# A change to a kernel

A Trainium2 kernel in raw Bass. Each change is traced through the code before it is run; then its result is given, and at the end why.

## The inputs

From the reference program:

~~~python
kernel_name = 'mk_gnn_resnorm_d4_gnn_r8_1c951b'
~~~

The reference program's inputs, by name, type and shape:

~~~text
x: float32 [12500, 32]
src: int32 [400000]
dst: int32 [400000]
edge_attr_3: float32 [400000, 3]
edge_weight: float32 [400000]
L0_gnn_W: float32 [32, 32]
L0_gnn_b: float32 [32]
L1_gnn_w: float32 [4, 32, 32]
L1_gnn_fc_w: float32 [1, 64]
L1_gnn_fc_b: float32 [1]
L1_gnn_bias: float32 [32]
L3_gnn_w1: float32 [1, 64]
L3_gnn_b1: float32 [64]
L3_gnn_w2: float32 [64, 384]
L3_gnn_b2: float32 [384]
~~~

## The kernel

This version passes the check below. Parts that the changes do not touch are left out, as marked.

~~~python
from contextlib import ExitStack, contextmanager
from math import pi, sqrt
import concourse.bass as bass
from concourse import mybir
F32 = mybir.dt.float32
I32 = mybir.dt.int32
U16 = mybir.dt.uint16
BF16 = mybir.dt.bfloat16
F16 = mybir.dt.float16
ALU = mybir.AluOpType
ACT = mybir.ActivationFunctionType
AX = mybir.AxisListType
P = 128
# ... lines 14 to 23 left out
GROUP = P * PER
# ... lines 25 to 42 left out
BATCH = 7
LOT = 14
QUAD = P // F
MUL = 8
# ... lines 47 to 50 left out
WIDE = 512
BLOCKS = -(-NODES // WIDE)
BINS_PER_BLOCK = WIDE // P
STRIP = 16
STRIPS_A_TURN = 4
STRIPS = STRIPS_A_TURN * -(-(EDGES // P + BLOCKS * BINS - 1 + BLOCKS * (STRIP - 1)) // (STRIP * STRIPS_A_TURN))
STRIP_TURNS = STRIPS // STRIPS_A_TURN
LOT_TILES = STRIP // 2
# ... lines 59 to 64 left out
    def sem(name):
        made.append(nc.alloc_semaphore(name))
        return made[-1]
    k.sem = sem
# ... lines 69 to 86 left out
    def wait(self, n=None):
# ... lines 88 to 97 left out
    return engine.bass.Fori(first, end, engines=[engine.engine], head_slot={engine.engine: 0})
# ... lines 99 to 108 left out
def setup(nc, k):
    with stage(nc, k) as ctx:
# ... lines 111 to 117 left out
        def _(pool):
# ... lines 119 to 124 left out
            pool.memset(k.ones[:], 1.0).then_inc(made, 1)
# ... lines 126 to 162 left out
def pack_edges(nc, k, q):
    CHUNKS = 5
    CHUNK = COLS // CHUNKS
    SIGNED = 52
    COMPARED = BINS + 1 - SIGNED
    with stage(nc, k) as ctx:
# ... lines 169 to 243 left out
        def _(pe):
            pe.wait_ge(order_found, 1)
            pe.matmul(in_order[:, 0:1], k.ones[:], ends[:, 3:4], start=True, stop=True).then_inc(order_summed, 1)
# ... lines 247 to 302 left out
    def sb(n, shape, dt=F32):
        return ctx.enter_context(nc.sbuf_tensor(f"{name}_{n}", shape, dt))
# ... lines 305 to 307 left out
    q.count, q.total, q.start, q.first = (sb(n, [P, BINS]) for n in ("count", "total", "start", "first"))
# ... lines 309 to 320 left out
def count_bins(act, k, q, steps, first=0, end=BINS + 1):
    with loop(act, first, end) as b:
        act.sem_clear(steps)
        act.activation(q.mine[:].bitcast(BF16), q.bins[:], ACT.Sign, bias=k.half_less[:, bass.ds(b, 1)],
# ... lines 325 to 331 left out
def sum_counts(pe, k, q, sums, summed):
    pe.matmul(sums[:, 0, 0:BINS], k.ones[:], q.count[:], start=True, stop=True)
    pe.matmul(sums[:, 1, 0:BINS], k.before[:], q.count[:], start=True, stop=True).then_inc(summed, 1)
def make_table(dve, s, k, q, sums, name):
    piece = GROUP // PIECES[name]
    one = k.ones[:, 0:1].broadcast_to([P, BINS])
# ... lines 338 to 411 left out
def place_bin(dve, s, k, q, b):
    mark_bin(dve, s, q, k.iota[:, bass.ds(b, 1)])
    rank_bin(dve, s, k.ones[:, 0:1], q, q.first[:, bass.ds(b, 1)])
# ... lines 415 to 518 left out
DEEP = 8
RING = 16
# ... lines 521 to 542 left out
def weighted_sum(nc, k, table, q):
    width = F + 1
    with stage(nc, k) as ctx:
        def sb(n, shape, count):
            return [ctx.enter_context(nc.sbuf_tensor(f"weighted_{n}{s}", shape, F32)) for s in range(count)]
        def sem(n, count):
            return [k.sem(f"weighted_{n}{s}") for s in range(count)]
# ... lines 550 to 553 left out
        hot = sb("hot", [P, PER, P], DEEP)
# ... lines 555 to 570 left out
        ones_set = k.sem("weighted_ones_set")
# ... lines 572 to 625 left out
        def _(dve):
# ... lines 627 to 637 left out
            def select(i, s, again):
# ... lines 639 to 649 left out
                dve.tensor_tensor(hot[b][:], spread(iota, 1, PER), spread(local, 2, P),
                                  ALU.is_equal).then_inc(hot_ready[b], 1)
            def one_turn(i, again, n=RING, place=None, ranks=RANKS):
                for s in range(n):
                    select(i, s, again)
                    if place is not None and s < ranks * SLOTS:
# ... lines 656 to 658 left out
                        elif step == 1:
                            rank_bin(dve, sort, iota[:, 1:2], q, q.first[:, bass.ds(at, 1)])
                        elif step == SLOTS - 1:
# ... lines 662 to 689 left out
        def _(pe):
            pe.wait_ge(zeroed, 1)
            open_sums(pe, total, zeros)
            def one_turn(i, n=RING):
                for s in range(n):
# ... lines 695 to 699 left out
                    for j in range(PER):
                        last = pe.matmul(total[:].rearrange("p n c -> p (n c)")[
                                             :, bass.ds(at[s % SLOTS * HALVES + j // COLUMNS], width)],
                                         hot[b][:, j, :], message[b][:, j, :], start=False, stop=False)
# ... lines 704 to 714 left out
        def _(act):
            def weigh(i, s, again):
# ... lines 717 to 720 left out
                for j in range(PER):
                    last = act.activation(message[b][:, j, 0:F], far[s][:, j, :], ACT.Copy,
                                          scale=rows[s][:, j, 2:3])
# ... lines 724 to 731 left out
            def count(b):
                act.sem_clear(count_steps)
                act.activation(q.mine[:].bitcast(BF16), q.bins[:], ACT.Sign, bias=k.half_less[:, bass.ds(b, 1)],
# ... lines 735 to 756 left out
def cut_tiles(nc, k):
    BATCH_COLS, LOOKED = 6, 2 * BINS + 1
    BATCHES = TILE_COLS // BATCH_COLS
    with stage(nc, k) as ctx:
        def sb(n, shape, dt=F32):
            return ctx.enter_context(nc.sbuf_tensor(f"cut_{n}", shape, dt))
        by_block = sb("by_block", [BINS, BLOCKS])
        cell = sb("cell", [BLOCKS, BINS])
        total, ends, start, last, crossed, upto = (
            sb(n, [BLOCKS, BINS]) for n in ("total", "ends", "start", "last", "crossed", "upto"))
# ... lines 767 to 776 left out
        turned, before, summed, based = (
            ctx.enter_context(nc.psum_tensor(f"cut_{n}", [P, 512], F32)) for n in ("turned", "before", "summed", "based"))
# ... lines 779 to 797 left out
        def _(dve):
# ... lines 799 to 804 left out
            s.step(dve.tensor_copy(cell[:], turned[0:BLOCKS, 0:BINS]))
# ... lines 806 to 808 left out
            one = k.ones[0:BLOCKS, 0:1].broadcast_to([BLOCKS, BINS])
# ... lines 810 to 880 left out
            s.step(dve.tensor_scalar(listed_block[:], block_of[:], float(WIDE), None, ALU.mult))
            s.step(dve.tensor_scalar(k.tile_source[:], bin_of[:], float(P), None, ALU.mult))
            s.step(dve.tensor_scalar(k.tile_destination[:], block_of[:], float(WIDE), None, ALU.mult))
# ... lines 884 to 886 left out
        def _(pe):
            pe.wait_ge(gathered, 1)
            pe.transpose(turned[0:BLOCKS, 0:BINS], by_block[:], k.ident[0:BINS, 0:BINS]).then_inc(in_rows, 1)
# ... lines 890 to 892 left out
            pe.matmul(summed[0:BLOCKS, 0:BINS], k.ones[0:BLOCKS, 0:BLOCKS], cell[:], start=True, stop=True
# ... lines 894 to 912 left out
def fill_tiles(nc, k, listed):
    CHUNK = 4
    CHUNKS = TILE_COLS // CHUNK
    LISTED_TILES = STRIP_TURNS * STRIP
    with stage(nc, k) as ctx:
# ... lines 918 to 920 left out
        turned = [ctx.enter_context(nc.psum_tensor(f"tile_turned{c}", [P, CHUNK, P], F32)) for c in range(2)]
# ... lines 922 to 931 left out
                pool.indirect_dma_start(
                    ends[:, c].rearrange("p e w -> p (e w)"), None, windows_of_edges,
                    bass.IndirectOffsetOnAxis(ap=k.tile_window[:, c:c + 1], axis=0)).then_inc(gathered, 16)
        @block.vector
        def _(dve):
            dve.wait_ge(gathered, 16 * TILE_COLS)
            for n in range(CHUNKS):
                dve.tensor_tensor(ends[:, cut(n), :, 1], ends[:, cut(n), :, 1],
                                  spread(k.tile_destination[:, cut(n)], 2, P), ALU.subtract
                                  ).then_inc(destination_ready, 1)
                dve.tensor_tensor(source[:, cut(n), :], ends[:, cut(n), :, 0],
                                  spread(k.tile_source[:, cut(n)], 2, P), ALU.subtract).then_inc(source_ready, 1)
        @block.tensor
        def _(pe):
            for n in range(CHUNKS):
                pe.wait_ge(destination_ready, n + 1)
                if n >= 2:
                    pe.wait_ge(copied, n - 1)
                for c in range(CHUNK):
                    last = pe.transpose(turned[n % 2][:, c, :], ends[:, n * CHUNK + c, :, 1], k.ident[:])
                last.then_inc(in_psum, 1)
        @block.scalar
        def _(act):
            for n in range(CHUNKS):
                act.wait_ge(in_psum, n + 1)
                act.copy(destination[:, :, cut(n)], turned[n % 2][:].rearrange("e c p -> e p c")).then_inc(copied, 1)
        @block.sync
        def _(sp):
            for n in range(2):
                for half in range(2):
                    s = 2 * n + half
                    sp.dma_start(
                        listed[(2 + n) * QUARTER:(2 + n) * QUARTER + 1, half * LISTED_TILES:(half + 1) * LISTED_TILES
                               ].rearrange("a (i j) -> a i j", j=STRIP),
                        k.tile_bin_dram[0:STRIPS * STRIP].rearrange("(a i s j) -> a s i j", a=1, s=STRIPS_A_TURN, j=STRIP)[
                            :, s]).then_inc(listed_in, 16)
                sp.dma_start(
                    listed[(2 + n) * QUARTER:(2 + n) * QUARTER + 1, 2 * LISTED_TILES:2 * LISTED_TILES + 2 * STRIP_TURNS
                           ].rearrange("a (i s) -> a i s", s=2),
                    k.tile_block_dram[0:STRIPS * STRIP].rearrange("(a i s j) -> a i s j", a=1, s=STRIPS_A_TURN, j=STRIP)[
                        :, :, 2 * n:2 * n + 2, 0], allow_slow_non_contiguous=True).then_inc(listed_in, 16)
            sp.wait_ge(source_ready, CHUNKS)
            sp.dma_start(k.tile_src_dram.rearrange("(p c e) -> p c e", p=P, e=P), source[:]).then_inc(stored, 16)
            sp.wait_ge(copied, CHUNKS)
            sp.dma_start(k.tile_dst_dram.rearrange("s e j -> e s j"),
                         destination[:].rearrange("e p (r j) -> e (p r) j", j=STRIP)).then_inc(stored, 16)
            sp.wait_ge(stored, 32)
            sp.wait_ge(listed_in, 16 * 6)
    k.bins_of_strip = [listed[(2 + s // 2) * QUARTER:(2 + s // 2) * QUARTER + 1,
                              s % 2 * LISTED_TILES:(s % 2 + 1) * LISTED_TILES] for s in range(STRIPS_A_TURN)]
    k.block_of_strip = [listed[(2 + n) * QUARTER:(2 + n) * QUARTER + 1,
                               2 * LISTED_TILES:2 * LISTED_TILES + 2 * STRIP_TURNS] for n in range(2)]
def hop_sum(nc, k, number):
    LOTS = 2 * STRIPS_A_TURN
    HOTS, TURNED, ROWS, SUMS = 2, 4, 2, 4
    BANK_TILES = LOT_TILES // 2
    with nc.sbuf_tensor(f"hop_{number}_sums", [PARTS * F, BLOCKS * WIDE], F32) as sums:
        with stage(nc, k) as ctx:
            def sb(n, shape, dt, count):
                return [ctx.enter_context(nc.sbuf_tensor(f"hop_{number}_{n}{q}", shape, dt)) for q in range(count)]
            def sem(n, count):
                return [k.sem(f"hop_{number}_{n}{q}") for q in range(count)]
            parts = sb("parts", [P, BINS, PARTS * F], BF16, 1)[0]
            line = sb("line", [P, STRIP * P], BF16, STRIPS_A_TURN)
            nodes = sb("nodes", [P, STRIP], F32, STRIPS_A_TURN)
            hots = sb("hots", [P, HOTS, LOT_TILES, WIDE], BF16, 1)[0]
            hot = [hots[:, q] for q in range(HOTS)]
            rest = hots[:].rearrange("p q j n -> p (q j n)").bitcast(F32)[:, 0:BINS * F].rearrange(
                "p (b f) -> p b f", f=F)
            overlay = k.place_i[:].bitcast(BF16)
            turned = [overlay[:, q * LOT_TILES * P:(q + 1) * LOT_TILES * P] for q in range(TURNED)]
            first = TURNED * LOT_TILES * P
            row = [overlay[:, first + q * LOT_TILES * PARTS * F:first + (q + 1) * LOT_TILES * PARTS * F].rearrange(
                "p (j w) -> p j w", w=PARTS * F) for q in range(ROWS)]
            wide_iota = sb("wide_iota", [P, WIDE], F16, 1)[0]
            node = sb("node", [P, 1], F32, 1)[0]
            rows_ps = [ctx.enter_context(nc.psum_tensor(f"hop_{number}_rows_ps{q}", [P, 2, 512], F32)) for q in range(2)]
            sums_ps = [ctx.enter_context(nc.psum_tensor(f"hop_{number}_sums_ps{q}", [P, 512], F32)) for q in range(SUMS)]
            strip_in, nodes_in = sem("strip_in", STRIPS_A_TURN), sem("nodes_in", STRIPS_A_TURN)
            turned_ready, hot_ready, rows_ready, rows_copied, lot_summed = (
# ... lines 1012 to 1021 stand in the diff
                    engine.wait_ge(of[lot % LOTS], i + 1 + lot // LOTS)
                elif not first:
                    engine.wait_ge(of[lot % LOTS], i)
            def wait_strip(engine, of, i, s, first):
                if s >= 0:
                    engine.wait_ge(of[s], i + 1)
                elif not first:
                    engine.wait_ge(of[s % STRIPS_A_TURN], i)
            @block.gpsimd
            def _(pool):
                pool.iota(node[:], pattern=[[1, 1]], base=0, channel_multiplier=1,
                          allow_small_or_imprecise_dtypes=True).then_inc(numbered, 1)
                pool.iota(wide_iota[:], pattern=[[1, WIDE]], base=0, channel_multiplier=0,
                          allow_small_or_imprecise_dtypes=True).then_inc(numbered, 1)
            @block.sync
            def _(sp):
                def one_turn(i, first):
                    for s in range(STRIPS_A_TURN):
# ... lines 1040 to 1045 stand in the diff
                        sp.dma_start(nodes[s][:].unsqueeze(1), k.tile_dst_dram[bass.ds(strip, 1), :, :].rearrange(
                            "s e j -> e s j")).then_inc(nodes_in[s], 16)
                one_turn(0, True)
                with loop(sp, 1, STRIP_TURNS) as i:
                    one_turn(i, False)
            @block.vector
            def _(dve):
                steps = Steps(dve, own)
                part = [parts[:, :, n * F:(n + 1) * F] for n in range(PARTS)]
                steps.step(dve.tensor_copy(part[0], k.hop_rows[:]))
                steps.wait()
                steps.step(dve.tensor_tensor(rest, k.hop_rows[:], part[0], ALU.subtract))
                steps.wait()
                steps.step(dve.tensor_copy(part[1], rest))
                steps.wait()
                steps.step(dve.tensor_tensor(part[2], rest, part[1], ALU.subtract))
                steps.wait()
                dve.sem_inc(split, 1)
                steps.step(dve.memset(sums[:], 0.0))
                steps.wait()
                dve.wait_ge(numbered, 2)
                def turn_sources(i, lot, first):
# ... lines 1068 to 1075 stand in the diff
                def mark_destinations(i, lot, first):
                    s, half = lot // 2, lot % 2
# ... lines 1078 to 1084 stand in the diff
                    last.then_inc(hot_ready[lot], 1)
                def add_strip(i, s, at):
                    dve.wait_ge(lot_summed[2 * s + 1], i + 1)
                    block_sums = sums[:, bass.ds(at, WIDE)]
                    dve.tensor_tensor(block_sums, block_sums, sums_ps[s % SUMS][0:PARTS * F, :], ALU.add
                                      ).then_inc(strip_added[s], 1)
                def blocks(i, n):
                    return values(nc, mybir.EngineType.DVE, k.block_of_strip[n], i * 2, 2, (BLOCKS - 1) * WIDE)
                def added(i, s):
                    dve.wait_ge(strip_added[s], i + 1)
                def one_lot(i, lot, first, last):
                    if lot + 2 < LOTS:
                        turn_sources(i, lot + 2, first)
                    elif not last:
                        turn_sources(i + 1, lot + 2 - LOTS, False)
                    mark_destinations(i, lot, first)
                def one_turn(i, first, last):
                    at = (None, None) if first else blocks(i - 1, 1)
                    at += blocks(i, 0)
                    for s in range(STRIPS_A_TURN):
                        one_lot(i, 2 * s, first, last)
                        if s >= 2:
                            if s > 2:
                                added(i, s - 3)
                            elif not first:
                                added(i - 1, STRIPS_A_TURN - 1)
                            add_strip(i, s - 2, at[s])
                        elif not first:
                            added(i - 1, s + 1)
                            add_strip(i - 1, s + 2, at[s])
                        one_lot(i, 2 * s + 1, first, last)
                turn_sources(0, 0, True)
                turn_sources(0, 1, True)
                turns(dve, STRIP_TURNS, one_turn)
                i = STRIP_TURNS - 1
                at = blocks(i, 1)
                for s in range(2, STRIPS_A_TURN):
                    added(i, s - 1)
                    add_strip(i, s, at[s - 2])
                added(i, STRIPS_A_TURN - 1)
            @block.tensor
            def _(pe):
                pe.wait_ge(split, 1)
                table = parts[:].rearrange("p b w -> p (b w)")
                def gather(i, lot, at, first):
                    wait_lot(pe, turned_ready, i, lot, first)
                    wait_lot(pe, rows_copied, i, lot - 2, first)
                    for j in range(LOT_TILES):
                        last = pe.matmul(
                            rows_ps[lot % 2][:, j // BANK_TILES, j % BANK_TILES * PARTS * F:(j % BANK_TILES + 1) * PARTS * F],
                            turned[lot % TURNED][:, j * P:(j + 1) * P],
                            table[:, bass.ds(at[j], PARTS * F)], start=True, stop=True)
                    last.then_inc(rows_ready[lot % LOTS], 1)
                def add_up(i, lot, first):
# ... lines 1139 to 1144 stand in the diff
                        last = pe.matmul(sums_ps[s % SUMS][0:PARTS * F, :], row[lot % ROWS][:, j, :], hot[lot % HOTS][:, j, :],
                                         start=(half == 0 and j == 0), stop=(half == 1 and j == LOT_TILES - 1))
                    last.then_inc(lot_summed[lot], 1)
                def bins(i, s, half):
                    return values(nc, mybir.EngineType.PE, k.bins_of_strip[s], i * STRIP + half * LOT_TILES, LOT_TILES,
                                  (BINS - 1) * PARTS * F)
                def one_turn(i, first, last):
                    for lot in range(LOTS):
                        if lot + 1 < LOTS:
                            gather(i, lot + 1, bins(i, (lot + 1) // 2, (lot + 1) % 2), first)
                        elif not last:
                            gather(i + 1, 0, bins(i + 1, 0, 0), False)
                        add_up(i, lot, first)
                gather(0, 0, bins(0, 0, 0), True)
                turns(pe, STRIP_TURNS, one_turn)
# ... lines 1160 to 1188 stand in the diff
            chosen = ctx.enter_context(nc.sbuf_tensor(f"hop_{number}_chosen", [PARTS * F, F], F32))
            chosen_ready, summed, own = (k.sem(f"hop_{number}_{n}") for n in ("chosen_ready", "summed", "own"))
            block = ctx.enter_context(nc.Block())
            @block.vector
            def _(dve):
                s = Steps(dve, own)
                s.step(dve.tensor_tensor(chosen[:], k.ident[0:PARTS * F, 0:F], k.ident[0:PARTS * F, F:2 * F], ALU.add))
                s.wait()
                dve.tensor_tensor(chosen[:], chosen[:], k.ident[0:PARTS * F, 2 * F:3 * F], ALU.add
                                  ).then_inc(chosen_ready, 1)
                dve.wait_ge(summed, 1)
                rows = k.hop_rows[:].rearrange("p b f -> p (b f)")
                s.step(dve.tensor_tensor(rows, rows, total[:].rearrange("p n c -> p (n c)")[:, 0:BINS * F], ALU.add))
                s.wait()
            @block.tensor
            def _(pe):
                pe.wait_ge(chosen_ready, 1)
                for b in range(BINS):
                    last = pe.matmul(total[:, b * F // 512, b * F % 512:b * F % 512 + F],
                                     sums[:, b * P:(b + 1) * P], chosen[:], start=True, stop=True)
                last.then_inc(summed, 1)
def push_rows(nc, k):
    with stage(nc, k) as ctx:
        def sb(n, shape, count, dt=F32):
            return [ctx.enter_context(nc.sbuf_tensor(f"push_{n}{s}", shape, dt)) for s in range(count)]
        def sem(n, count):
            return [k.sem(f"push_{n}{s}") for s in range(count)]
        def nth(i, s):
            return i * (RING // SLOTS) + s // SLOTS
        place = sb("place", [P, PER], RING)
        moved = sb("moved", [P, PER], RING)
        index = sb("index", [P, PER], RING, I32)
        row = sb("row", [P, PER, FAR], RING)
        line = sb("line", [P, GROUP], SLOTS)
        bin_hot = sb("bin_hot", [P, PER, BINS], SLOTS, BF16)
        src_bin = sb("src_bin", [P, GROUPS * PER], 1)[0]
        blank = sb("blank", [P, P], 1, BF16)[0]
        unit = sb("unit", [P, 1], 1, BF16)[0]
        turned = sb("turned", [P, P, PER], SLOTS)
        off_centre = sb("off_centre", [P, GROUPS * PER], 1)[0]
        trash, node = sb("trash", [P, RING, PER], 1)[0], sb("node", [P, 1], 1)[0]
        near = ctx.enter_context(nc.psum_tensor("push_near", [P, SLOTS, 512], F32))
        node_ps = ctx.enter_context(nc.psum_tensor("push_node", [P, 512], F32))[:, 0:1]
        cells = ctx.enter_context(nc.psum_tensor("push_cells", [P, 512], F32))
        place_in, index_ready, row_ready, written = (sem(n, RING) for n in (
            "place_in", "index_ready", "row_ready", "written"))
        line_in, turned_ready, near_ready, near_copied, bins_marked, bins_counted = (sem(n, SLOTS) for n in (
            "line_in", "turned_ready", "near_ready", "near_copied", "bins_marked", "bins_counted"))
        dst_ready = sem("dst_ready", RING)
        units_set, cells_closed, cells_kept = (sem(n, 1)[0] for n in ("units_set", "cells_closed", "cells_kept"))
        numbered, cleared, begun, place_begun, own = (sem(n, 1)[0] for n in (
            "numbered", "cleared", "begun", "place_begun", "vector_steps"))
        block = ctx.enter_context(nc.Block())
        entry = k.entry["by_dst"]
        @block.sync
        def _(sp):
            def one_turn(i, again, n=RING):
                sp.sem_clear(place_begun)
                for s in range(n):
                    b = s % SLOTS
                    if b == 0:
                        at = numbers(nc, mybir.EngineType.SP, entry[0], i, s, EDGES)
                    if again:
                        sp.wait_ge(index_ready[s], i)
                        sp.sem_inc(place_begun, 1)
                    for h in range(HALVES):
                        sp.dma_start(place[s][:, h * COLUMNS:(h + 1) * COLUMNS],
                                     k.place_dram[bass.ds(at[b * HALVES + h], PIECE)].rearrange(
                                         "(p j) -> p j", p=P)).then_inc(place_in[s], 16)
            all_turns(sp, one_turn)
        @block.gpsimd
        def _(pool):
            pool.iota(trash[:], pattern=[[GROUP, RING], [1, PER]], base=TRASH, channel_multiplier=PER,
                      allow_small_or_imprecise_dtypes=True).then_inc(numbered, 1)
            pool.iota(node[:], pattern=[[1, 1]], base=0, channel_multiplier=1,
                      allow_small_or_imprecise_dtypes=True).then_inc(numbered, 1)
            def one_turn(i, again, n=RING):
                pool.sem_clear(begun)
                for s in range(n):
                    pool.wait_ge(index_ready[s], i + 1)
# ... lines 1269 to 1280 left out
        def _(dve):
# ... lines 1282 to 1292 left out
            steps.step(dve.tensor_copy(node_ps, node[:]))
# ... lines 1294 to 1299 left out
            def one_turn(i, again, n=RING):
                steps.restart()
                for s in range(n):
# ... lines 1303 to 1308 left out
                    dve.tensor_tensor(turned[b][:].rearrange("n p j -> n (p j)"), line[b][:],
                                      node_ps.broadcast_to([P, GROUP]), ALU.is_equal).then_inc(turned_ready[b], 1)
# ... lines 1311 to 1330 left out
        def _(pe):
            pe.wait_ge(units_set, 2)
            pe.matmul(cells[:, 0:P], blank[:], blank[:], start=True, stop=False)
            def one_turn(i, again, n=RING):
                for s in range(n):
# ... lines 1336 to 1338 left out
                    pe.wait_ge(turned_ready[b], nth(i, s) + 1)
                    if again or s >= SLOTS:
                        pe.wait_ge(near_copied[b], nth(i, s))
                    for j in range(PER):
                        last = pe.matmul(near[:, b, j * FAR:(j + 1) * FAR], turned[b][:, :, j],
# ... lines 1344 to 1355 left out
        def _(act):
            def load_line(i, s, again):
                b = s % SLOTS
                if again or s >= SLOTS:
                    act.wait_ge(turned_ready[b], nth(i, s))
                act.dma_start(line[b][:].unsqueeze(1), k.local_dram[
# ... lines 1362 to 1365 left out
            def one_turn(i, first, n=RING):
                for s in range(n):
# ... lines 1368 to 1371 left out
                    elif n == RING:
# ... lines 1373 to 1386 left out
def project_parts(nc, k, ctx, name, memory, source, depth, weights, width, finish):
    BATCHES = BINS // BATCH
    def sem(n):
        return k.sem(f"{name}_{n}")
    staged = [ctx.enter_context(nc.sbuf_tensor(f"{name}_staged{c}", [P, BATCH, depth], F32)) for c in range(2)]
    turned = [ctx.enter_context(nc.sbuf_tensor(f"{name}_turned{c}", [depth, BATCH, P], F32)) for c in range(2)]
# ... lines 1393 to 1408 left out
    def tensor(pe):
# ... lines 1410 to 1415 left out
        for n in range(BATCHES):
# ... lines 1417 to 1419 left out
            for b in range(BATCH):
                last = pe.matmul(out[n % 2][:, b * width:(b + 1) * width], turned[n % 2][:, b, :], weights,
                                 start=True, stop=True)
            last.then_inc(multiplied, 1)
    def scalar(act):
        for n in range(BATCHES):
            act.wait_ge(rows_turned, n + 1)
            act.copy(turned[n % 2][:].rearrange("f b p -> f (b p)"),
# ... lines 1428 to 1432 left out
def project_quads(nc, k, ctx, name, memory, rows, weights, width, finish, stage_rows=None):
    LOTS = BINS // LOT
    def sem(n):
        return k.sem(f"{name}_{n}")
    turned = [ctx.enter_context(nc.sbuf_tensor(f"{name}_turned{c}", [P, 512], F32)) for c in range(2)]
    turned_ps, out = memory
    rows_ready, rows_turned, copied, multiplied, finished = (
        sem(n) for n in ("rows_ready", "rows_turned", "copied", "multiplied", "finished"))
    own = sem("steps")
    quads = [(q * P, q * QUAD, min(QUAD, LOT - q * QUAD)) for q in range(-(-LOT // QUAD))]
    def vector(dve):
# ... lines 1444 to 1447 left out
        dve.sem_inc(rows_ready, 1)
        for n in range(LOTS):
# ... lines 1450 to 1453 left out
    def tensor(pe):
# ... lines 1455 to 1460 left out
        pe.wait_ge(rows_ready, 1)
        turn_rows(0)
        for n in range(LOTS):
            if n + 1 < LOTS:
# ... lines 1465 to 1468 left out
            for at, first, bins in quads:
                last = pe.matmul(out[n % 2][:, first * width:(first + bins) * width],
                                 turned[n % 2][0:bins * F, at:at + P], weights[0:bins * F, 0:bins * width],
                                 start=True, stop=True)
            last.then_inc(multiplied, 1)
    def scalar(act):
        for n in range(LOTS):
            act.wait_ge(rows_turned, n + 1)
            whole, _, bins = quads[-1]
            act.copy(turned[n % 2][:, 0:whole], turned_ps[n % 2][:, 0:whole]).then_inc(copied, 1)
            act.copy(turned[n % 2][0:bins * F, whole:whole + P],
# ... lines 1480 to 1494 left out
def normalize_parts(nc, k, ctx, name, before=None, after=None):
# ... lines 1496 to 1525 left out
    def scalar(act):
        act.wait_ge(variance_ready, 1)
        act.activation(mean[:], spread_of[:], ACT.Sqrt, bias=k.eps[:], scale=1.0 / F).then_inc(deviation_ready, 1)
    return vector, scalar, ready
def normalize(nc, k, name, before=None, after=None, store=()):
# ... lines 1531 to 1549 left out
def first_update_parts(nc, k, ctx):
# ... lines 1551 to 1561 left out
    def after(dve, s):
        s.step(dve.tensor_copy(k.degree[:], sums[:, :, F]))
        s.step(dve.tensor_copy(k.far_rows[:, :, 0:F], k.x[:]))
        for half in range(2):
            s.step(dve.tensor_tensor(k.scorer_parts[:], k.w1_by_f[:],
                                     spread(k.fc[:, half * F:(half + 1) * F], 1, HEADS), ALU.mult))
            s.wait()
            for q in range(QUAD):
                own = slice(q * F, (q + 1) * F)
                at = (2 * q + half) * HEADS
# ... lines 1572 to 1576 left out
        lot = slice(n * LOT, (n + 1) * LOT)
# ... lines 1578 to 1595 left out
def bound_parts(nc, k, ctx):
# ... lines 1597 to 1600 left out
    turned = ctx.enter_context(nc.psum_tensor("extremes_turned", [P, 512], F32))
# ... lines 1602 to 1604 left out
    def vector(dve):
# ... lines 1606 to 1614 left out
        s.step(dve.tensor_reduce(extreme[:], turned[0:2 * HEADS, 0:P], AX.X, ALU.max))
# ... lines 1616 to 1630 left out
    def tensor(pe):
        pe.wait_ge(found, 1)
        pe.transpose(turned[0:2 * HEADS, 0:P], extremes[:], k.ident[:]).then_inc(in_rows, 1)
# ... lines 1634 to 1637 left out
def attend(nc, k):
# ... lines 1639 to 1641 left out
    with stage(nc, k) as ctx:
        def sb(n, shape, dt, count):
            return [ctx.enter_context(nc.sbuf_tensor(f"att_{n}{s}", shape, dt)) for s in range(count)]
        def sem(n, count):
            return [k.sem(f"att_{n}{s}") for s in range(count)]
# ... lines 1647 to 1672 left out
        hot, absent = sb("hot", [P, PER, P], F32, 2), sb("absent", [P, PER, P], F32, 2)
# ... lines 1674 to 1704 left out
        CHUNK = 448
# ... lines 1706 to 1723 left out
        def general_vector(dve):
# ... lines 1725 to 1730 left out
            def select(i, s):
# ... lines 1732 to 1738 left out
                own_steps.step(dve.tensor_tensor(hot[c][:], spread(k.iota[:], 1, PER),
# ... lines 1740 to 1825 left out
        def general_tensor(pe):
# ... lines 1827 to 1829 left out
            def turn_hot(i, s):
# ... lines 1831 to 1834 left out
                for j in range(PER):
                    last = pe.transpose(hot_ps[:, j * P:(j + 1) * P], hot[c][:, j, :], k.ident[:])
# ... lines 1837 to 1855 left out
            def sum_nodes(i, s):
# ... lines 1857 to 1859 left out
                for j in range(PER):
                    last = pe.matmul(part[c][:, 0:HEADS * W], hot[c][:, j, :], message[c][:, j, :],
# ... lines 1862 to 1873 left out
        def general_scalar(act):
            def hide(i, s):
                c = s % 2
                act.wait_ge(hot_ready[c], turn(i, s, 2))
                act.activation(absent[c][:], hot[c][:], ACT.Copy, bias=-BIG, scale=BIG).then_inc(absent_ready[c], 1)
# ... lines 1879 to 2155 left out
def after_hops(nc, k):
# ... lines 2157 to 2161 left out
    with nc.sbuf_tensor("rows_of_conv", [P, BINS, CONV], F32) as table:
# ... lines 2163 to 2169 left out
def radial_weights(nc, k):
# ... lines 2171 to 2177 left out
    with stage(nc, k) as ctx:
# ... lines 2179 to 2181 left out
        def _(dve):
# ... lines 2183 to 2190 left out
            for out, of, scale in (
# ... lines 2192 to 2197 left out
                s.step(dve.tensor_scalar(out, of, scale, None, ALU.mult))
# ... lines 2199 to 2202 left out
def convolve(nc, k):
    with stage(nc, k) as ctx:
        def sb(n, shape, count):
            return [ctx.enter_context(nc.sbuf_tensor(f"conv_{n}{s}", shape, F32)) for s in range(count)]
        def sem(n, count):
            return [k.sem(f"conv_{n}{s}") for s in range(count)]
# ... lines 2209 to 2212 left out
        away = sb("away", [P, PER, P], 1)[0]
        hot = sb("hot", [P, PER, P], 2)
        turned = sb("turned", [P, PER, 3, 3, MUL], 2)
# ... lines 2216 to 2235 left out
        own, copied, ones_set = (sem(n, 1)[0] for n in ("vector_steps", "scalar_steps", "ones_set"))
# ... lines 2237 to 2287 left out
        def _(act):
            for c in range(2):
                act.activation(hidden[c][HIDDEN:P, :, :],
                               k.ident[HIDDEN:P, HIDDEN:HIDDEN + 1].unsqueeze(2).broadcast_to([P - HIDDEN, P, PER]),
                               ACT.Copy).then_inc(ones_set, 1)
            act.wait_ge(ones_set, 2)
            def hide(i, s, again):
# ... lines 2295 to 2298 left out
                act.activation(hidden[c][0:HIDDEN, :, :], weights[slot][:], ACT.Relu,
                               bias=k.b3a[:], scale=k.w3a[:]).then_inc(hidden_ready[c], 1)
# ... lines 2301 to 2303 left out
            def one_turn(i, first, last):
                for s in range(SLOTS):
# ... lines 2306 to 2320 left out
                    for j in range(PER):
                        act.activation(away[:, j, :], k.iota[:], ACT.Abs,
                                       bias=k.local[:, bass.ds((i * SLOTS + s) * PER + j, 1)],
                                       scale=-1.0).then_inc(copied, 1)
# ... lines 2325 to 2329 left out
                    act.activation(hot[c][:], away[:], ACT.Relu, bias=k.ones[:, 0:1], scale=-1.0
# ... lines 2331 to 2337 left out
        def _(pe):
# ... lines 2339 to 2349 left out
            def sum_nodes(i, s):
# ... lines 2351 to 2354 left out
                for j in range(PER):
                    h = j // COLUMNS
                    last = pe.matmul(part[c][:, h * F:(h + 1) * F], hot[c][:, j, :],
# ... lines 2358 to 2370 left out
        def _(dve):
# ... lines 2372 to 2390 left out
            def turn_vectors(s):
                return step(dve.tensor_tensor(
                    turned[s % 2][:].rearrange("p j n o m -> p (j n o m)"),
# ... lines 2394 to 2408 left out
            def one_group(i, s, before, added, pending):
# ... lines 2410 to 2433 left out
                n_factors = step(dve.tensor_reduce(factors[s][:, :, MUL:2 * MUL],
                                                   turned[c][:, :, 0].rearrange("p j o v -> p j v o"), AX.X, ALU.add))
                n_crossed = step(dve.tensor_tensor(pair[s][:, :, :, MUL:BLOCK], turned[c][:, :, 1], turned[c][:, :, 2],
# ... lines 2437 to 2488 left out
def gnn_kernel(nc, x, src, dst, edge_attr_3, edge_weight, L0_gnn_W, L0_gnn_b, L1_gnn_w, L1_gnn_fc_w,
# ... lines 2490 to 2511 left out
    with ExitStack() as ctx:
        def sb(name, shape, dt=F32):
            return ctx.enter_context(nc.sbuf_tensor(name, shape, dt))
        k.iota, k.ident, k.before, k.ones = (sb(n, [P, P]) for n in ("iota", "ident", "before", "ones"))
# ... lines 2516 to 2531 left out
        k.update = sb("update", [P, LOT, F])
        setup(nc, k)
        k.place_i = ctx.enter_context(nc.sbuf_tensor("place_i", [P, COLS], I32))
        with ExitStack() as sorting:
            k.rows = sorting.enter_context(nc.sbuf_tensor("rows_by_dst", [P, COLS, BY_DST], F32))
# ... lines 2537 to 2547 left out
        with nc.sbuf_tensor("source_of_edge", [P, GROUPS * PER], I32) as k.source, \
                nc.sbuf_tensor("first_node_by_dst", [P, LISTED["by_dst"]], F32) as k.first_node["by_dst"], \
                nc.sbuf_tensor("sums_first", [P, BINS * (F + 1)], F32) as k.sums, \
                nc.sbuf_tensor("far_rows_sb", [P, BINS, FAR], F32) as k.far_rows:
# ... lines 2552 to 2559 left out
        with nc.sbuf_tensor("hop_rows", [P, BINS, F], F32) as k.hop_rows:
            with nc.sbuf_tensor("attention", [P, BINS * HEADS * (F + 1)], F32) as k.attention, \
                    nc.sbuf_tensor("denominator", [P, BATCH, HEADS], F32) as k.denominator, \
                    nc.sbuf_tensor("share", [P, BATCH, HEADS], F32) as k.share:
                attend(nc, k)
                attention_update(nc, k)
            with nc.sbuf_tensor("window_of_tile", [P, TILE_COLS], I32) as k.tile_window, \
                    nc.sbuf_tensor("first_source_of_tile", [P, TILE_COLS], F32) as k.tile_source, \
                    nc.sbuf_tensor("first_destination_of_tile", [P, TILE_COLS], F32) as k.tile_destination:
# ... lines 2569 to 2576 left out
        with nc.sbuf_tensor("sums", [P, BINS * (F + 1)], F32) as k.sums:
# ... lines 2578 to 2597 left out
~~~

## The check

Each version is built for the chip and then run in the instruction-level simulator with its race detector on. The run must end, and the outputs must be finite and agree with the reference within bounds. A version can fail by a data race, a semaphore race, a deadlock, NaN or inf, wrong values, a read of memory that it has not written, or a refusal by the build. The simulator fills memory that was never written with NaN and refuses most reads of bytes that still belong to an earlier tile. The race detector takes semaphore waits and drains, with what follows from them, as order. Queue order serves between TensorE's matmuls and transposes, except in the row-tile case below; on another engine it does not order a compute instruction's write after an earlier compute instruction's read, whatever the distance. It also counts as data races, when nothing orders them, two engines on one PSUM bank and 32-partition quadrant, reads included; two matmuls from different row tiles of one tiling mode into one bank and quadrant; and two Pool instructions in which different Q7 cores both read or both write the same 16 partitions, the cores being counted from each operand's start partition. A wait on an engine's compute instruction covers its earlier compute instructions. Most reads of SBUF or PSUM bytes last written under another tensor's name are refused, padding included.

## Change 1, to the kernel above

~~~diff
--- before.py
+++ after.py
@@ -1012,10 +1012,9 @@
                 sem(n, LOTS) for n in ("turned_ready", "hot_ready", "rows_ready", "rows_copied", "lot_summed"))
             strip_added = sem("strip_added", STRIPS_A_TURN)
             numbered, own = sem("numbered", 1)[0], sem("vector_steps", 1)[0]
-            split, less_set = (sem(n, 1)[0] for n in ("split", "less_set"))
-            away_found = sem("away_found", STRIPS_A_TURN)
-            less_node = sb("less_node", [P, 1], F32, 1)[0]
-            away = sb("away", [P, LOT_TILES * P], BF16, 2)
+            split = sem("split", 1)[0]
+            away_found, last_hot_ready = sem("away_found", LOTS), sem("last_hot_ready", LOTS)
+            away = sb("away", [P, WIDE], BF16, 2)
             block = ctx.enter_context(nc.Block())
             def wait_lot(engine, of, i, lot, first):
                 if lot >= 0:
@@ -1040,6 +1039,7 @@
                         if not first:
                             sp.wait_ge(turned_ready[2 * s + 1], i)
                             sp.wait_ge(hot_ready[2 * s + 1], i)
+                            sp.wait_ge(last_hot_ready[2 * s + 1], i)
                         strip = i * STRIPS_A_TURN + s
                         sp.dma_start(line[s][:].unsqueeze(1), k.tile_src_dram.rearrange("(s e) -> s e", e=STRIP * P)[
                             bass.ds(strip, 1), :].partition_broadcast(P)).then_inc(strip_in[s], 16)
@@ -1068,8 +1068,6 @@
                     s, half = lot // 2, lot % 2
                     if half == 0:
                         dve.wait_ge(strip_in[s], (i + 1) * 16)
-                    if half:
-                        return
                     wait_lot(dve, rows_ready, i, lot - TURNED, first)
                     dve.tensor_scalar(turned[lot % TURNED], line[s][:, half * LOT_TILES * P:(half + 1) * LOT_TILES * P],
                                       node[:, 0:1], None, ALU.is_equal).then_inc(turned_ready[lot], 1)
@@ -1078,7 +1076,7 @@
                     if half == 0:
                         dve.wait_ge(nodes_in[s], (i + 1) * 16)
                     wait_lot(dve, lot_summed, i, lot - HOTS, first)
-                    for j in range(LOT_TILES):
+                    for j in range(LOT_TILES - 1):
                         last = dve.tensor_scalar(hot[lot % HOTS][:, j, :], wide_iota[:],
                                                  nodes[s][:, half * LOT_TILES + j:half * LOT_TILES + j + 1],
                                                  None, ALU.is_equal)
@@ -1139,6 +1137,7 @@
                     s, half = lot // 2, lot % 2
                     wait_lot(pe, rows_copied, i, lot, first)
                     wait_lot(pe, hot_ready, i, lot, first)
+                    wait_lot(pe, last_hot_ready, i, lot, first)
                     if half == 0:
                         wait_strip(pe, strip_added, i, s - SUMS, first)
                     for j in range(LOT_TILES):
@@ -1160,29 +1159,28 @@
             @block.scalar
             def _(act):
                 act.wait_ge(numbered, 2)
-                act.activation(less_node[:], node[:], ACT.Copy, scale=-1.0).then_inc(less_set, 1)
-                act.wait_ge(less_set, 1)
-                def turn_sources(i, lot, first):
+                def mark_last(i, lot, first):
                     s, half = lot // 2, lot % 2
-                    act.wait_ge(strip_in[s], (i + 1) * 16)
-                    wait_lot(act, rows_ready, i, lot - TURNED, first)
-                    act.activation(away[s % 2][:], line[s][:, half * LOT_TILES * P:(half + 1) * LOT_TILES * P], ACT.Abs,
-                                   bias=less_node[:, 0:1]).then_inc(away_found[s], 1)
-                    act.wait_ge(away_found[s], i + 1)
-                    act.activation(turned[lot % TURNED], away[s % 2][:], ACT.Relu, bias=k.ones[:, 0:1], scale=-1.0
-                                   ).then_inc(turned_ready[lot], 1)
+                    if half == 0:
+                        act.wait_ge(nodes_in[s], (i + 1) * 16)
+                    column = (half + 1) * LOT_TILES - 1
+                    act.activation(away[lot % 2][:], wide_iota[:], ACT.Abs, bias=nodes[s][:, column:column + 1],
+                                   scale=-1.0).then_inc(away_found[lot], 1)
+                    wait_lot(act, lot_summed, i, lot - HOTS, first)
+                    act.wait_ge(away_found[lot], i + 1)
+                    act.activation(hot[lot % HOTS][:, LOT_TILES - 1, :], away[lot % 2][:], ACT.Relu,
+                                   bias=k.ones[:, 0:1], scale=-1.0).then_inc(last_hot_ready[lot], 1)
                 def one_turn(i, first, last):
                     for lot in range(LOTS):
                         wait_lot(act, rows_ready, i, lot, first)
                         wait_lot(act, lot_summed, i, lot - ROWS, first)
                         act.copy(row[lot % ROWS].rearrange("p (b j) w -> p b (j w)", b=2),
                                  rows_ps[lot % 2][:, :, 0:BANK_TILES * PARTS * F]).then_inc(rows_copied[lot], 1)
-                        if lot % 2 == 0:
-                            if lot + 3 < LOTS:
-                                turn_sources(i, lot + 3, first)
-                            elif not last:
-                                turn_sources(i + 1, lot + 3 - LOTS, False)
-                turn_sources(0, 1, True)
+                        if lot + 1 < LOTS:
+                            mark_last(i, lot + 1, first)
+                        elif not last:
+                            mark_last(i + 1, 0, False)
+                mark_last(0, 0, True)
                 turns(act, STRIP_TURNS, one_turn)
         with stage(nc, k) as ctx:
             total = ctx.enter_context(nc.psum_tensor(f"hop_{number}_total", [P, 7, 512], F32))
~~~

### Trace

1. The diff, in order.
   - Semaphores and buffers: `less_set` and `less_node` go. `away_found` grows from 4 to 8, `last_hot_ready` (8) is new, and `away` shrinks from 1024 to `WIDE` = 512 bf16 columns, still two copies.
   - SP: one more wait, `last_hot_ready[2 * s + 1]`, before `line[s]` and `nodes[s]` are reloaded.
   - VectorE `turn_sources`: the early return for odd lots goes, so all eight `turned` lots are written there.
   - VectorE `mark_destinations`: j runs 0..6 instead of 0..7.
   - TensorE `add_up`: one more wait, on `last_hot_ready`.
   - ScalarE: `turn_sources` is replaced by `mark_last`, which writes `hot[lot % HOTS][:, 7, :]`, and its schedule changes.

2. Semaphore budget. The hop has 4 + 4 (`strip_in`, `nodes_in`), 5 × 8, `strip_added` 4, `numbered`, `own`, `split`, then 8 + 8, which is 71. The change adds 11. The Trainium skill gives 256 per core, and what else is held at this point is not printed. SBUF use falls, since `away` loses 2 × 1024 bytes and `less_node` goes.

3. Operands. `act.activation(away[lot % 2][:], wide_iota[:], ACT.Abs, bias=nodes[s][:, column:column + 1], scale=-1.0)` reads F16 and an F32 [P, 1] pointer and writes bf16, all in SBUF. Shapes are [P, 512] on both sides. The result is |node − n|. Is bf16 rounding harmful? Integer distances of 1 or more never round below 1, so Relu(1 − away) is 1 at equality and 0 elsewhere. The column is (half + 1) × 8 − 1, i.e. 7 or 15, which matches the omitted j = 7 at `half * LOT_TILES + j`. The values close.

4. VectorE odd lots. Lot 1 has no `strip_in` wait of its own, but lot 0 on the same engine waited for `strip_in[0]` ≥ 16 and both halves come from that one DMA. `turn_sources(i, lot + 2)` waits `rows_ready[lot - 2]`, which frees `turned[(lot + 2) % 4]`. In turn 0, lot 2 makes lot 4 after `rows_ready[0]` ≥ 1. At lot 6, `turn_sources(i + 1, 0, False)` waits `rows_ready[4]` ≥ i + 1. The ring is covered.

5. Reload by SP. For turn i it waits `turned_ready[2s+1]` ≥ i, which is now VectorE's and covers both halves of `line[s]`. `hot_ready[2s+1]` covers VectorE's reads of `nodes[s]`, and `last_hot_ready[2s+1]` covers ScalarE's earlier Abs reads. The next `nodes_in` increments also follow ScalarE's wait through that last semaphore. No semaphore race is found there.

6. Deadlock? ScalarE does `mark_last(0)`, copy 0, `mark_last(1)`, copy 1, `mark_last(2)`. The last waits `lot_summed[0]` ≥ 1, which needs `rows_copied[0]`, `hot_ready[0]` and `last_hot_ready[0]`, all due earlier. TensorE issues gather 2 before add_up 1, so `rows_ready[2]` comes in time for copy 2. At lot 7, `mark_last(i + 1, 0, False)` waits `lot_summed[6]` ≥ i + 1, and add_up 6 precedes it on TensorE without needing that work. No cycle.

7. Ring reuse of `hot` and `away`. `hot[lot % 2]` slot 7 is rewritten after `lot_summed[lot - 2]`. `away[lot % 2]` is rewritten by the Abs of lot + 2. Its last reader, the Relu of lot, is on the same engine. Is there a wait between them? The copy of row lot + 1 stands just before that Abs. For lot = 0, `mark_last(2)` follows copy 1, which waits `rows_ready[1]`; that alone orders nothing about Relu 0. Copy 2 has not run, and `wait_lot(act, lot_summed, i, lot - ROWS)` at lot 1 is negative in turn 0. But TensorE's gather 1 comes before add_up 0, so the order must come through something else: by then ScalarE has waited `away_found[1]` ≥ 1, raised by an Abs issued after Relu 0. The check states that a wait on an engine's compute instruction covers its earlier compute instructions, so Relu 0 is covered. This closes.

8. The bytes of `hot` in the prologue. Who else uses them? `rest = hots[:].rearrange("p q j n -> p (q j n)").bitcast(F32)[:, 0:BINS * F]` is laid on the same tensor. VectorE writes it with `dve.tensor_tensor(rest, k.hop_rows[:], part[0], ALU.subtract)` and reads it in `dve.tensor_copy(part[1], rest)` and `dve.tensor_tensor(part[2], rest, part[1], ALU.subtract)`. Only then does `dve.sem_inc(split, 1)` come.

9. Do the ranges overlap? `hot[0]` is 8 × 512 bf16 = 8192 bytes per partition, and its slot 7 is bytes 7168 to 8191. `rest` is bytes 0 to 4 × BINS × F − 1, so it reaches slot 7 if BINS × F > 1792. The line that sets BINS is left out, but the `total` tile `[P, 7, 512]` is indexed by `b * F // 512` for b < BINS. Seven banks, if all are needed, mean BINS × F above 3072, so `rest` has more than 12288 bytes. With F = 32 and BINS a multiple of `LOT` = 14, BINS = 98 gives 12544. `hot[0]` slot 7 then lies wholly inside `rest`.

10. What orders ScalarE's first write there? The path is `act.wait_ge(numbered, 2)`, which is Pool's two iotas, then `mark_last(0, 0, True)`: `nodes_in[0]` ≥ 16 from an SP DMA that in the first turn waits for nothing printed, Abs, then `wait_lot(act, lot_summed, 0, -2, True)`. With lot negative and `first` true that helper emits no wait. `away_found[0]` ≥ 1 is ScalarE's own. Then the Relu writes `hot[0][:, 7, :]`.
    No wait on `split`, on VectorE's `own`, or on any VectorE increment lies on that path. TensorE waits `split`, but ScalarE's first dependence on TensorE is `rows_ready[0]`, after `mark_last(0, 0)`.

11. Was this protected before? The old ScalarE wrote only `away`, `less_node`, `turned` (on `place_i`) and `row`, never `hots`. VectorE alone filled `hot`, after its own `steps.wait()` calls. The Relu can now land while VectorE writes or reads `rest`, so write against write and write against read are both unordered.

12. Weighing. The rings, the SP reload, the arithmetic and the progress of the steady loop all close. The prologue does not: the Relu into `hot[0]` slot 7 and VectorE's three accesses of `rest` share bytes with no chain of waits. The detector works on order, so this should show on any schedule, ahead of any corrupted part of the table. Both views belong to one tensor name, so a stale-name refusal is not the likely form. The forecast is a data race.

Verdict before the run: it fails with a data race (chance of passing: 4 in 100).

### Result

The version failed with a data race.

~~~text
RaceCondition: Single-core race (core 0)
WRITE(hop_0_hots0) without proper synchronization with prior op WRITE(hop_0_hots0) which is DVE instruction #11203, but this WRITE is only synchronized with DVE instructions through #11201.
Prior Instruction I-19064 : DVE TensorTensor wait:S[hop_0_vector_steps0]>=1 out=[dt.float32@hop_0_hots0_set:[[4096, 128], [1, 3136]]] in=[dt.float32@hop_rows_set:[[3136, 128], [1, 3136]], dt.bfloat16@hop_0_parts0_set:[[9408, 128], [96, 98], [1, 32]]] op=AluOpType.subtract  update:S[hop_0_vector_steps0]++1
Current Instruction I-21239 : ACT Activation wait:S[hop_0_away_found0]>=1 out=[dt.bfloat16@hop_0_hots0_set+3584:[[8192, 128], [1, 512]]] in=[dt.bfloat16@hop_0_away0_set:[[512, 128], [1, 512]], dt.float32@ones_set:[[128, 128], [1, 1]], -1, 0] func=ActivationFunctionType.Relu  update:S[hop_0_last_hot_ready0]++1
~~~

## Trying a fix

Step 10 found it. Prior I-19064, DVE #11203, writes `rest`, 3136 F32 or 12544 bytes; current I-21239 is the ACT Relu at element 3584, byte 7168, `hot[0]` slot 7. ScalarE is synchronized with DVE only through #11201, so it has to wait for `split`.

~~~diff
--- before.py
+++ after.py
@@ -1181,4 +1181,5 @@
                         elif not last:
                             mark_last(i + 1, 0, False)
+                act.wait_ge(split, 1)
                 mark_last(0, 0, True)
                 turns(act, STRIP_TURNS, one_turn)
~~~

VectorE raises `split` only after `steps.wait()` covers both reads and the write of `rest`, so the first Relu follows all three. Slot 7 of `hot[1]` starts at byte 15360, beyond `rest`. The wait adds no semaphore or space and closes no cycle, because VectorE reaches `sem_inc(split, 1)` without ScalarE. The remaining risk is a hidden fault in the reuse of `away` or in left-out lines. Chance of passing: 91 in 100.

The patched version passed the check.

The run confirms that `act.wait_ge(split, 1)` cures the race and that no second fault shows in the check; the patched version was not run on a chip. No part of the change is given up. The body of `Steps` is left out; that `steps.wait()` waits for the steps before it is read from its use and from the `hop_0_vector_steps0` wait in the message. The wait also holds back the first Abs, which does not touch `hots`; a wait between that Abs and the first Relu, in the first trip only, would keep that overlap, but was not tried.

## Why change 1 failed

The check takes waits, with what follows from them, as order between engines, so ScalarE's first write into `hots` needs a wait, direct or through a chain, that covers the last use of `rest`. Before the change only VectorE wrote `hot`, behind its own `steps.wait()` calls. The Trainium skill's architecture page calls unsynchronised access by two engines to the same memory a real hazard, so on a chip `part[1]`, `part[2]` or the `hot` slot could be corrupted.

The trace in hindsight. The forecast was right. Step 10 decided it, by listing ScalarE's waits up to the first Relu and finding no VectorE increment among them; steps 8 and 9 supplied the shared bytes. The recounts hold: 8 + 40 + 4 + 3 + 16 = 71 semaphores in the hop, 60 before, so 11 added. Step 9 guessed `F = 32` and `BINS = 98`, as the line that sets BINS is left out; the message confirms both. The pass of the patched version bears out steps 4 to 7 on order and progress, as far as the check goes.

To carry over. When work on a buffer moves to another engine, look for other views of the same tensor used as scratch earlier, and check that the new engine's first write is ordered, by a direct wait or through other waits, after every earlier read and write of the shared bytes, especially where a ring wait is skipped on the first trip.
